# Reordered tail schedule for the last three quads, with Silu replacing the tanh gate there and two scale buffers instead of three

A Trainium2 kernel in raw Bass, reviewed for correctness before it was run.

## The reference

~~~python
import numpy as np
import jax
import jax.numpy as jnp
def _softmax(x, axis=-1):
    return jax.nn.softmax(x, axis=axis)
def _gelu(x):
    return jax.nn.gelu(x, approximate=True)
def _silu(x):
    return jax.nn.silu(x)
def _sigmoid(x):
    return jax.nn.sigmoid(x)
def _layernorm(x, axis=-1, eps=1e-05):
    m = jnp.mean(x, axis=axis, keepdims=True)
    v = jnp.var(x, axis=axis, keepdims=True)
    return (x - m) / jnp.sqrt(v + eps)
def _scatter_add(tgt, idx, src, axis=0):
    return tgt.at[idx].add(src)
def _segment_sum(src, seg, n):
    return jax.ops.segment_sum(src, seg, n)
kernel_name = 'mk_xattn_ffn_d1_seqx_r8_e0f634'
def setup_inputs(seed: int=0):
    np.random.seed(seed)
    _w = jnp.asarray
    def _rec_inputs():
        import jax
        import jax.numpy as jnp
        _rk = jax.random.key(seed)
        x = -0.0002928 + 1 * jax.random.normal(jax.random.fold_in(_rk, 1), (128, 64, 128), jnp.float32)
        _lenS = 64 - jax.random.randint(jax.random.fold_in(_rk, 7), (128,), 0, max(1, 64 // 4) + 1, jnp.int32)
        _lenS2 = 64 - jax.random.randint(jax.random.fold_in(_rk, 8), (128,), 0, max(1, 64 // 4) + 1, jnp.int32)
        _ctx_1024P = jax.random.normal(jax.random.fold_in(_rk, 11), (128, 16, 128), jnp.float32)
        _ctx_1024c = jax.random.dirichlet(jax.random.fold_in(_rk, 511), 0.3 * jnp.ones((16,), jnp.float32), (128, 64))
        _ctx_1024t = jnp.einsum('bsk,bkd->bsd', _ctx_1024c, _ctx_1024P)
        _ctx_1024t = _ctx_1024t * jax.lax.rsqrt(jnp.mean(jnp.square(_ctx_1024t)) + 1e-12) * 0.953939
        ctx_1024 = -1.39393e-06 + 0.999914 * (_ctx_1024t + 0.3 * jax.random.normal(jax.random.fold_in(_rk, 611), (128, 64, 128), jnp.float32))
        _validS = jnp.arange(64)[None, :] < _lenS[:, None]
        _validS2 = jnp.arange(64)[None, :] < _lenS2[:, None]
        _causal = jnp.tril(jnp.ones((64, 64), dtype=bool))
        mask_BxS2_bf0 = jnp.logical_not(jnp.ones((128, 64), dtype=bool))
        return (x, ctx_1024, mask_BxS2_bf0)
    x, ctx_1024, mask_BxS2_bf0 = _rec_inputs()
    def _L0_xattn_setup():
        import jax, jax.numpy as jnp
        import numpy as np
        DIM = 128
        HEADS = 16
        DIM_HEAD = 64
        INNER = HEADS * DIM_HEAD
        B, N = (2, 256)
        SCALE = DIM_HEAD ** (-0.5)
        key = jax.random.key(seed)
        ks = jax.random.split(key, 9)
        s_in = 1.0 / np.sqrt(DIM)
        s_inner = 1.0 / np.sqrt(INNER)
        return {'q': jax.random.normal(ks[0], (B, N, DIM), jnp.float32), 'k': jax.random.normal(ks[1], (B, N, DIM), jnp.float32), 'v': jax.random.normal(ks[2], (B, N, DIM), jnp.float32), 'Wq': jax.random.normal(ks[3], (DIM, INNER), jnp.float32) * s_in, 'Wk': jax.random.normal(ks[4], (DIM, INNER), jnp.float32) * s_in, 'Wv': jax.random.normal(ks[5], (DIM, INNER), jnp.float32) * s_in, 'Wo': jax.random.normal(ks[6], (INNER, DIM), jnp.float32) * s_inner, 'bo': jax.random.normal(ks[7], (DIM,), jnp.float32) * s_inner, 'mask': jnp.zeros((B, N), dtype=bool)}
    _L0_xattn_all = _L0_xattn_setup()
    _L0_xattn_in = {k: v for k, v in _L0_xattn_all.items() if k in ('Wq', 'Wk', 'Wv', 'Wo', 'bo')}
    del _L0_xattn_all
    def _L0_ffn_setup():
        import jax, jax.numpy as jnp
        import numpy as np
        HIDDEN = 128
        INNER = 512
        def _weight_quant(w):
            scale = 1.0 / jnp.clip(jnp.mean(jnp.abs(w)), 1e-05)
            wq = jnp.clip(jnp.round(w * scale), -1.0, 1.0) / scale
            return w + jax.lax.stop_gradient(wq - w)
        def _act_quant(x):
            scale = 127.0 / jnp.clip(jnp.max(jnp.abs(x), axis=-1, keepdims=True), 1e-05)
            xq = jnp.clip(jnp.round(x * scale), -128.0, 127.0) / scale
            return x + jax.lax.stop_gradient(xq - x)
        def _bitlinear(x, w):
            return jnp.einsum('bsi,oi->bso', _act_quant(x), _weight_quant(w))
        key = jax.random.key(seed)
        k0, k1, k2, k3 = jax.random.split(key, 4)
        x = jax.random.normal(k0, (4, 256, HIDDEN), dtype=jnp.float32)
        w_gate = jax.random.normal(k1, (INNER, HIDDEN), dtype=jnp.float32) / np.sqrt(HIDDEN)
        w_up = jax.random.normal(k2, (INNER, HIDDEN), dtype=jnp.float32) / np.sqrt(HIDDEN)
        w_down = jax.random.normal(k3, (HIDDEN, INNER), dtype=jnp.float32) / np.sqrt(INNER)
        return {'x': x, 'w_gate': w_gate, 'w_up': w_up, 'w_down': w_down}
    _L0_ffn_all = _L0_ffn_setup()
    _L0_ffn_in = {k: v for k, v in _L0_ffn_all.items() if k in ('w_gate', 'w_up', 'w_down')}
    del _L0_ffn_all
    return {'x': x, 'ctx_1024': ctx_1024, 'mask_BxS2_bf0': mask_BxS2_bf0, 'L0_xattn_Wq': _L0_xattn_in['Wq'], 'L0_xattn_Wk': _L0_xattn_in['Wk'], 'L0_xattn_Wv': _L0_xattn_in['Wv'], 'L0_xattn_Wo': _L0_xattn_in['Wo'], 'L0_xattn_bo': _L0_xattn_in['bo'], 'L0_ffn_w_gate': _L0_ffn_in['w_gate'], 'L0_ffn_w_up': _L0_ffn_in['w_up'], 'L0_ffn_w_down': _L0_ffn_in['w_down']}
def reference(x, ctx_1024, mask_BxS2_bf0, L0_xattn_Wq, L0_xattn_Wk, L0_xattn_Wv, L0_xattn_Wo, L0_xattn_bo, L0_ffn_w_gate, L0_ffn_w_up, L0_ffn_w_down):
    import jax
    import jax.numpy as jnp
    def _L0_xattn_ref(q, k, v, Wq, Wk, Wv, Wo, bo, mask):
        import jax, jax.numpy as jnp
        import numpy as np
        DIM = 128
        HEADS = 16
        DIM_HEAD = 64
        INNER = HEADS * DIM_HEAD
        B, N = (2, 256)
        SCALE = DIM_HEAD ** (-0.5)
        b, n, _ = q.shape
        h, d = (HEADS, DIM_HEAD)
        def split_heads(x):
            return x.reshape(b, n, h, d).transpose(0, 2, 1, 3)
        qh = split_heads(q @ Wq)
        kh = split_heads(k @ Wk)
        vh = split_heads(v @ Wv)
        dots = jnp.einsum('bhid,bhjd->bhij', qh, kh) * SCALE
        mask_value = -jnp.finfo(dots.dtype).max
        dots = jnp.where(mask[:, None, None, :], mask_value, dots)
        causal = jnp.triu(jnp.ones((n, n), dtype=bool), k=1)
        dots = jnp.where(causal[None, None, :, :], mask_value, dots)
        attn = jax.nn.softmax(dots, axis=-1)
        out = jnp.einsum('bhij,bhjd->bhid', attn, vh)
        out = out.transpose(0, 2, 1, 3).reshape(b, n, h * d)
        return out @ Wo + bo
    def _L0_ffn_ref(x, w_gate, w_up, w_down):
        import jax, jax.numpy as jnp
        import numpy as np
        HIDDEN = 128
        INNER = 512
        def _weight_quant(w):
            scale = 1.0 / jnp.clip(jnp.mean(jnp.abs(w)), 1e-05)
            wq = jnp.clip(jnp.round(w * scale), -1.0, 1.0) / scale
            return w + jax.lax.stop_gradient(wq - w)
        def _act_quant(x):
            scale = 127.0 / jnp.clip(jnp.max(jnp.abs(x), axis=-1, keepdims=True), 1e-05)
            xq = jnp.clip(jnp.round(x * scale), -128.0, 127.0) / scale
            return x + jax.lax.stop_gradient(xq - x)
        def _bitlinear(x, w):
            return jnp.einsum('bsi,oi->bso', _act_quant(x), _weight_quant(w))
        gate = jax.nn.silu(_bitlinear(x, w_gate))
        up = _bitlinear(x, w_up)
        return _bitlinear(gate * up, w_down)
    x = x + _L0_xattn_ref(_layernorm(x, axis=-1), ctx_1024, ctx_1024, L0_xattn_Wq, L0_xattn_Wk, L0_xattn_Wv, L0_xattn_Wo, L0_xattn_bo, mask_BxS2_bf0)
    x = x + _L0_ffn_ref(_layernorm(x, axis=-1), L0_ffn_w_gate, L0_ffn_w_up, L0_ffn_w_down)
    return x
_drawn_inputs = setup_inputs
def setup_inputs(seed=0):
    import zlib
    import numpy as np
    out = dict(_drawn_inputs(seed))
    spreads = {}
    factors = {}
    for name, (base, spread) in spreads.items():
        noise = np.random.default_rng([zlib.crc32(name.encode()), seed]).standard_normal(out[name].shape)
        drawn = base * np.exp(spread * noise) if base else spread * noise
        out[name] = jnp.asarray(drawn.astype(out[name].dtype))
    for name, factor in factors.items():
        out[name] = (out[name] * factor).astype(out[name].dtype)
    return out
~~~

## The kernel before

This version passed the check below.

Parts that the change does not touch are left out, as marked.

~~~python
import math
from contextlib import ExitStack
import numpy as np
import concourse.bass as bass
from concourse import mybir
F32 = mybir.dt.float32
F32R = mybir.dt.float32r
BF16 = mybir.dt.bfloat16
U8 = mybir.dt.uint8
ALU = mybir.AluOpType
ACT = mybir.ActivationFunctionType
AX = mybir.AxisListType.X
AXY = mybir.AxisListType.XY
P = 128
FLT_MAX = float(np.finfo(np.float32).max)
ROUND = 1.5 * 2.0**23
EPS_LN = 1e-5
EPS_Q = 1e-5
QMAX = 127.0
def build(nc, v_mem, x, x_t, ctx_t, mask, wq, wk, wv, wo, bo, ffn_w, ident, causal, out):
    GROUPS, D, GP = x.shape[0], x.shape[3], x.shape[2]
    HP = wq.shape[1]
    H = 2 * HP
    DH = 64
    F = ffn_w.shape[2]
    FB = F // P
    TILES = GROUPS * GP
    QB, S = 4, 64
    R = P // QB
    QUADS = TILES // 2
    LAST = QUADS - 1
    BANK = 512
    SCALE = DH ** -0.5
    assert D == P and 2 * S == P and 2 * R == S and H == 16 and GP == 4 and GROUPS % 2 == 0 and F == BANK
    with ExitStack() as es:
        sb = lambda name, shape, dt=F32: es.enter_context(nc.sbuf_tensor(name, shape, dt))
        sem = lambda name: es.enter_context(nc.semaphore(name))
        ps = lambda name, n: es.enter_context(nc.psum_tensor(name, [P, n * BANK], F32))
# ... lines 39 to 87 left out
        xn2 = sb("xn2", [P, 2, D])
        xq = sb("xq", [P, 2, D])
        xq_t = sb("xq_t", [P, 2, P], BF16)
        amax2, clip2, qs2 = (sb(n, [P, 2]) for n in ("amax2", "clip2", "qs2"))
        g_half, h_scale, o_scale, qs3 = ([sb(f"{n}{i}", [P, 2]) for i in range(2)]
                                         for n in ("g_half", "h_scale", "o_scale", "qs3"))
        gated = sb("gated", [P, 2, F])
        gated_end = sb("gated_end", [P, 2, F])
        hid_t_end = sb("hid_t_end", [P, 2, FB, P], BF16)
        hid = sb("hid", [P, 2, F])
        hid_b = sb("hid_b", [P, 2, F], BF16)
        hid_t = sb("hid_t", [P, 2, FB, P], BF16)
        o_scale.append(sb("o_scale2", [P, 2]))
        amax3, clip3, rec3 = (sb(n, [P, 2]) for n in ("amax3", "clip3", "rec3"))
        end_buf = kp[0][:, :, :].rearrange("p a b -> p (a b)")
        prob_up = [prob_up[:, :, :, :], end_buf[:, 0:1024].rearrange("p (c h j) -> p c h j", c=2, j=R)]
        prob_low = [prob_low[:, :, :], end_buf[:, 1024:1536].rearrange("p (h j) -> p h j", j=R)]
        prob_t = [prob_t[:, :, :], end_buf[:, 1536:3072].rearrange("p (a i) -> p a i", i=P)]
        vp = [vp[:, :, :, :, :], end_buf[:, 3072:7168].rearrange("p (b c a e) -> p b c a e", b=QB, c=2, e=D)]
        hid = [hid[:, :, :], end_buf[:, 7168:8192].rearrange("p (c f) -> p c f", f=F)]
        gated = [[gated[:, c, :] for c in range(2)], [gated_end[:, c, :] for c in range(2)]]
        hid_t = [hid_t[:, :, :, :], hid_t_end[:, :, :, :]]
        last = lambda n: n // LAST
        scratch = kp[1][:, :, :].rearrange("p a b -> p (a b)")
        cut = lambda i, n=1024: scratch[:, i * 1024:i * 1024 + n]
# ... lines 113 to 150 left out
        HEAD_ORDER = [8 * half + 2 * k + par for half in range(2) for par in range(2) for k in range(4)]
        SUM_STEPS, LN1_STEPS, LN2_STEPS, H_STEPS = 4, 5, 12, 10
        V_UNITS = K_UNITS = 8
        K_BANK, N_BANK = (4, 5, 6, 7), (0, 1, 2, 3)
        GATE_BANK = {(LAST - 2, 0): (7, 0), (LAST - 2, 1): (1, 2), (LAST - 1, 0): (7, 0), (LAST - 1, 1): (1, 2),
                     (LAST, 0): (6, 5), (LAST, 1): (7, 0)}
        gate_bank = lambda n, c: GATE_BANK.get((n, c), (6, 7))
        END_BANK = (3, 6, 7, 0, 1, 2, 3, 6)
# ... lines 159 to 164 left out
        FILL = "o0 o1 o2 o3 k0 k1 o4 k2 o5 k3 o6 k4 o7 k5 k6 k7"
        FIRST_FILL = [("v", 0, u) for u in range(V_UNITS)]
# ... lines 167 to 174 left out
        PERIODS = range(QUADS - 2)
        block = es.enter_context(nc.Block())
        @block.sync
        def _(sp):
# ... lines 179 to 214 left out
            def save_row(n, u):
                jh, h4 = u // QB, u % QB
                if n >= 2:
                    sp.wait_ge(vp_loaded, 16 * (n - 1))
                sp.wait_ge(rows_evac, V_UNITS * n + u + 1)
                sp.dma_start(v_mem[n % 2, h4 * R:(h4 + 1) * R, :, jh, :], v_rows[u][:, :, :].rearrange("p a e -> p (a e)")).then_inc(rows_saved[u], 16)
            def load_v(n):
# ... lines 222 to 271 left out
        def _(pe):
# ... lines 273 to 297 left out
            def v_unit(n, u, dst):
# ... lines 299 to 302 left out
                mm(dst, ct_lo[par][:, cols], hi, start=False, stop=False)
                mm(dst, ct_hi[par][:, cols], lo, start=False, stop=True).then_inc(rows_ready, 1)
            def make_n(half):
                pe.wait_ge(wvo_in, 32)
# ... lines 307 to 332 left out
            def mean_weights():
                pe.wait_ge(absum_done, 3)
                pe.wait_ge(const_set, 4)
                mm(ps_g[:, 0:3], ones_sb, f_sum, start=True, stop=True).then_inc(mean_ready, 1)
            def fill(n, i):
                i += len(FIRST_FILL) if n == 0 else 0
# ... lines 339 to 355 left out
                else:
                    v_unit(m, u, banks[fill_bank(n, i)])
            def fill_end(n, u):
                if u >= 6:
                    pe.wait_ge(rows_evac, V_UNITS * n + u - 5)
                elif u >= 3:
                    pe.wait_ge(biased, 3 * n + 2 + u // 5)
                elif u:
                    pe.wait_ge(h_step, H_STEPS * (n - 3) + 4)
                else:
                    pe.wait_ge(*evacuated(n - 2, len(fills(n - 2)) - 1))
                v_unit(n, u, banks[END_BANK[u]])
            def scores(n):
                g, r0, par = n // 2, n % 2, n // 2 % 2
                if r0 == 0:
# ... lines 371 to 403 left out
            def attend(n):
                pe.wait_ge(pt_evac, 3 * n + 3)
                pe.wait_ge(vp_loaded, 16 * (n + 1 + last(n)))
                if n and n < LAST:
                    pe.wait_ge(x1_done, n)
# ... lines 409 to 416 left out
                        t = mm(dst[r * R:(r + 1) * R, D:2 * D], pt[:, HP + a, r * R:(r + 1) * R], w[:, r, 0, a, :],
                               start=(a == 0), stop=(a == QB - 1))
                t.then_inc(attn_ready, 1)
            def turn_hid(n, c):
                pe.wait_ge(hq_ready, 2 * n + c + 1)
                for k in range(FB):
                    t = nc.tensor.transpose(banks[1 + c][:, k * P:(k + 1) * P], hid[1][:, c, k * P:(k + 1) * P], id_sb[:])
                t.then_inc(ht_ready, 1)
            def keep_clock(n, step, count):
                pe.wait_ge(h_step, H_STEPS * n + step)
                for _ in range(count):
                    mm(banks[3], xq_t[:, 0, :], wg_t[:], start=True, stop=True)
            def down(n):
                if n == LAST:
                    pe.wait_ge(ht_evac, 2)
                else:
                    pe.wait_ge(ht_moved, 32 * n + 32)
                if n == LAST - 2:
                    pe.wait_ge(x1_done, n + 2)
                    pe.wait_ge(xqt_evac, n + 2)
                elif n > LAST - 2:
                    pe.wait_ge(x2_done, 2 * n)
                for c in range(2):
                    for k in range(FB):
                        t = mm(down_bank(n)[:, c * D:(c + 1) * D], hid_t[last(n)][:, c, k, :], wd_t[:, k, :], start=(k == 0), stop=(k == FB - 1))
                t.then_inc(down_ready, 1)
            def late(n):
# ... lines 444 to 447 left out
                mm(ps_b[:, col:col + D], late_rep[:, n % 2 * QB:n % 2 * QB + QB, :].rearrange("p b i -> p (b i)"), n_sum[:],
                   start=True, stop=True).then_inc(late_ready, 1)
            def transpose_xq(n):
                for c in range(2):
# ... lines 452 to 454 left out
            def gate_up(n, c):
# ... lines 456 to 460 left out
                if n == LAST:
                    pe.wait_ge(*((pt_evac, 3 * n + 3), (h_step, H_STEPS * (n - 1) + 2))[c])
                elif n == LAST - 1 and c == 0:
                    pe.wait_ge(h_step, H_STEPS * (n - 1) + 4)
                elif n == LAST - 2:
                    pe.wait_ge(rows_evac, V_UNITS * LAST + 4 + 2 * c)
                elif c == 0 and n:
                    pe.wait_ge(h_step, H_STEPS * (n - 1) + 4)
                elif c == 1 and n < LAST - 2:
                    pe.wait_ge(h_step, H_STEPS * n + 1)
                mm(banks[g_bank], xq_t[:, c, :], wg_t[:], start=True, stop=True).then_inc(gate_ready, 1)
                if c == 1 and n < LAST - 2:
                    pe.wait_ge(h_step, H_STEPS * n + 2)
                mm(banks[u_bank], xq_t[:, c, :], wu_t[:], start=True, stop=True).then_inc(up_ready, 1)
            def prob_transposes(n, part):
                src = (prob_low if part == 2 else prob_up)[last(n)]
                flat = (src if part == 2 else src[:, part, :, :]).rearrange("p h j -> p (h j)")
# ... lines 478 to 484 left out
                elif n == LAST - 1:
                    pe.wait_ge(rows_evac, V_UNITS * LAST + 6 + part)
                elif part == 1:
                    pe.wait_ge(nsum_done, 1)
# ... lines 489 to 522 left out
                    prob_transposes(n, 0)
                if live(n):
                    prob_transposes(n, 1)
                if live(n, 1):
                    gate_up(n - 1, 1)
                for i in range(12, 16):
                    fill(n, i)
                if live(n):
                    prob_transposes(n, 2)
            A, B = LAST - 1, LAST
            scores(A)
            attend(A - 1)
            scores(B)
            fill_end(B, 0)
            fill_end(B, 1)
            fill_end(B, 2)
            fill_end(B, 3)
            fill_end(B, 4)
            fill_end(B, 5)
            late(A)
            late(B)
            down(A - 2)
            transpose_xq(A - 1)
            fill_end(B, 6)
            fill_end(B, 7)
            gate_up(A - 1, 0)
            gate_up(A - 1, 1)
            prob_transposes(A, 0)
            prob_transposes(A, 1)
            prob_transposes(A, 2)
            attend(A)
            prob_transposes(B, 0)
            prob_transposes(B, 1)
            prob_transposes(B, 2)
            attend(B)
            transpose_xq(A)
            gate_up(A, 0)
            gate_up(A, 1)
            transpose_xq(B)
            gate_up(B, 0)
            gate_up(B, 1)
            keep_clock(A, 5, 4)
            keep_clock(B, 2, 6)
            keep_clock(B, 4, 5)
            keep_clock(B, 5, 3)
            down(A - 1)
            turn_hid(B, 0)
            turn_hid(B, 1)
            down(A)
            down(B)
        @block.scalar
        def _(act):
            copy = lambda dst, src, **kw: nc.scalar.activation(dst, src, ACT.Copy, **kw)
            flat = lambda t: t.rearrange("p a d -> p (a d)")
            def round_ctx(g):
                act.wait_ge(ctx_loaded[g % 2], 16 * (g // 2 + 1))
                copy(ct_hi[g % 2][:], ct[g % 2][:]).then_inc(cthi_ready, 1)
            round_ctx(0)
            def take_m(k):
                act.wait_ge(m_ready, k + 1)
                copy(flat(m_hi[:, k % 2, 4 * (k // 2):4 * (k // 2) + 4, :]), banks[k], scale=SCALE).then_inc(m_hi_done, 1)
            take_m(0)
            take_m(1)
            def take_k(par, h, n, bank):
                act.wait_ge(k_ready, n)
                copy(kp[par][:, h, :].rearrange("p (c b j) -> p c b j", b=QB, j=R),
                     banks[bank].rearrange("p (c j b) -> p c b j", b=QB, j=R)).then_inc(k_evac, 1)
            def take_n(k):
                act.wait_ge(n_ready, k + 1)
                copy(flat(n_hi[:, k % 2, 4 * (k // 2):4 * (k // 2) + 4, :]), banks[N_BANK[k]]).then_inc(n_hi_done, 1)
            for n, h in enumerate(HEAD_ORDER):
                take_k(0, h, n + 1, K_BANK[n % 4])
# ... lines 595 to 602 left out
            round_ctx(1)
            def exponential(n, c):
                act.wait_ge(shifted, 2 * n + c + 1)
                t = (prob_up, prob_low)[c][last(n)]
                nc.scalar.activation(t, t, ACT.Exp).then_inc(exp_done, 1)
            def take_n_sum():
                act.wait_ge(nsum_ready, 1)
                copy(n_sum[:], ps_a[:, 0:D], scale=1.0 / (S * R)).then_inc(nsum_done, 1)
            def take_row(n, u, bank):
                act.wait_ge(rows_ready, V_UNITS * n + u + 1)
                if n:
                    act.wait_ge(rows_saved[u], 16 * n)
                copy(flat(v_rows[u][:, :, :]), banks[bank]).then_inc(rows_evac, 1)
            def take(n, i):
                i += len(FIRST_FILL) if n == 0 else 0
                if i >= len(fills(n)):
                    return
                kind, m, u = fills(n)[i]
                if kind == "k":
                    take_k((m // 2 + 1) % 2, 8 * (m % 2) + u, H + K_UNITS * m + u + 1, i % 4)
                else:
                    take_row(m, u, fill_bank(n, i))
            def round_hid(n, c):
                act.wait_ge(h_step, H_STEPS * n + 9)
                copy(hid[last(n)][:, c, :], hid[last(n)][:, c, :], scale=qs3[last(n)][:, c:c + 1], bias=ROUND).then_inc(hq_ready, 1)
            def take_xq(n):
                act.wait_ge(xqt_ready, n + 1)
                copy(xq_t[:, :, :].rearrange("p c i -> p (c i)"), out_bank(n)[:, 2 * D:4 * D],
                     bias=-ROUND).then_inc(xqt_evac, 1)
            def take_hid(c):
                act.wait_ge(ht_ready, c + 1)
                copy(flat(hid_t[1][:, c, :, :]), banks[1 + c], bias=-ROUND).then_inc(ht_evac, 1)
            def tanh(n, c):
                act.wait_ge(gate_ready, 2 * n + c + 1)
                act.wait_ge(ln2_step, LN2_STEPS * n + 11)
                nc.scalar.activation(gated[last(n)][c], banks[gate_bank(n, c)[0]], ACT.Tanh, scale=g_half[last(n)][:, c:c + 1]).then_inc(tanh_done, 1)
            def take_probs(n, part):
                act.wait_ge(pt_ready, 3 * n + part + 1)
                copy(flat(prob_t[last(n)][:, 4 * part:4 * part + 4, :]), banks[pt_bank(n, part)]).then_inc(pt_evac, 1)
            for n in PERIODS:
                if live(n, 2):
                    round_hid(n - 2, 0)
                    round_hid(n - 2, 1)
                if n == 0:
                    for i in range(-V_UNITS, -2):
                        take(0, i)
                    exponential(0, 0)
                    take(0, -2)
# ... lines 651 to 674 left out
                if live(n, 1):
                    tanh(n - 1, 1)
                take(n, 12)
                if live(n) and n % 2 == 1 and n // 2 + 2 < GROUPS:
                    round_ctx(n // 2 + 2)
                for i in range(13, 16):
                    take(n, i)
                if live(n):
                    take_probs(n, 2)
            A, B = LAST - 1, LAST
            round_hid(A - 2, 0)
            round_hid(A - 2, 1)
            exponential(A, 0)
            exponential(A, 1)
            take_row(B, 0, END_BANK[0])
            take_row(B, 1, END_BANK[1])
            take_row(B, 2, END_BANK[2])
            take_row(B, 3, END_BANK[3])
            exponential(B, 0)
            take_row(B, 4, END_BANK[4])
            exponential(B, 1)
            take_row(B, 5, END_BANK[5])
            take_xq(A - 1)
            take_row(B, 6, END_BANK[6])
            take_row(B, 7, END_BANK[7])
            tanh(A - 1, 0)
            tanh(A - 1, 1)
            take_probs(A, 0)
            take_probs(A, 1)
            take_probs(A, 2)
            take_probs(B, 0)
            take_probs(B, 1)
            take_probs(B, 2)
            take_xq(A)
            tanh(A, 0)
            tanh(A, 1)
            round_hid(A - 1, 0)
            round_hid(A - 1, 1)
            take_xq(B)
            tanh(B, 0)
            tanh(B, 1)
            round_hid(A, 0)
            round_hid(A, 1)
            round_hid(B, 0)
            round_hid(B, 1)
            take_hid(0)
            take_hid(1)
        @block.vector
        def _(dve):
            v = nc.vector
            v.memset(zeros, 0.0).then_inc(const_set, 1)
            v.memset(ones_sb, 1.0).then_inc(const_set, 1)
            v.memset(neg_half[:], -0.5).then_inc(const_set, 1)
            v.memset(neg_round[:], -ROUND).then_inc(const_set, 1)
            flat = lambda t: t.rearrange("p a d -> p (a d)")
            n_part = QUADS // 4
            def make_bias(k):
                quads = slice(k * n_part, (k + 1) * n_part)
                masked = mask_u8[:, k * n_part * S:(k + 1) * n_part * S].rearrange("p (n j) -> p n j", j=S)
                v.scalar_tensor_tensor(bias_up[:, quads, :], masked, -FLT_MAX,
                                       causal_sb[:, 0:S].rearrange("p (o j) -> p o j", o=1).broadcast_to([P, n_part, S]),
                                       ALU.mult, ALU.min).then_inc(bias_done, 1)
                v.scalar_tensor_tensor(bias_low[:, quads, :], masked[:, :, 0:R], -FLT_MAX,
                                       causal_sb[:, S:].rearrange("p (o j) -> p o j", o=1).broadcast_to([P, n_part, R]),
                                       ALU.mult, ALU.min).then_inc(bias_done, 1)
            def centre_wq(half):
                dve.wait_ge(wqk_in[half], 32)
                w = w_t[1][:, 4 * half:4 * half + 4, :]
                v.tensor_reduce(wq_mean[:, 4 * half:4 * half + 4], w, AX, ALU.add).then_inc(wq_sum, 1)
                dve.wait_ge(wq_sum, half + 1)
                v.scalar_tensor_tensor(w, wq_mean[:, 4 * half:4 * half + 4].rearrange("p (a o) -> p a o", o=1).broadcast_to([P, 4, D]),
                                       -1.0 / D, w, ALU.mult, ALU.add).then_inc(wq_centred, 1)
            def ln1_stats(m):
                g = m // 2
# ... lines 749 to 754 left out
                dve.wait_ge(ln1_step, LN1_STEPS * m + 4)
                v.tensor_scalar(ve1[:], mv1[:, :, 1], EPS_LN, None, ALU.add).then_inc(ln1_step, 1)
            def sum_ctx(g):
                dve.wait_ge(ctx_loaded[g % 2], 16 * (g // 2 + 1))
                v.tensor_reduce(late_sum[g % 2][:].rearrange("p (r b) -> p r b", b=QB),
                                ct[g % 2][:].rearrange("p (r c j b) -> p r c b j", c=2, b=QB, j=R)[:, :, 1, :, :], AX,
                                ALU.add).then_inc(latesum_done, 1)
            def low_part(dst, src, hi, factor, done):
                v.scalar_tensor_tensor(flat(dst), src, factor, flat(hi).bitcast(F32),
                                       ALU.mult, ALU.subtract).then_inc(done, 1)
            def m_low(k):
                dve.wait_ge(m_hi_done, k + 1)
# ... lines 767 to 787 left out
            dve.wait_ge(bias_done, 8)
            v.tensor_reduce(bias_top[:], bias_low[:], AX, ALU.max).then_inc(unseen_step, 1)
            dve.wait_ge(unseen_step, 1)
            v.tensor_scalar(unseen[:], bias_top[:], -FLT_MAX, float(R), ALU.is_le, ALU.mult).then_inc(unseen_step, 1)
            dve.wait_ge(unseen_step, 2)
            n_low(2)
            n_low(3)
            def sum_weights():
                dve.wait_ge(ffn_in, 48)
                for w in range(3):
                    v.tensor_reduce(f_sum[:, w:w + 1], tern[w], AX, ALU.add, apply_absolute_value=True).then_inc(absum_done, 1)
            def make_ternary():
                dve.wait_ge(mean_ready, 1)
                v.tensor_scalar(ws[:], ps_g[:, 0:3], 1.0 / (F * D), EPS_Q, ALU.mult, ALU.max).then_inc(mean_done, 1)
                dve.wait_ge(mean_done, 1)
                v.reciprocal(ws_rec[:], ws[:]).then_inc(mean_done, 1)
                v.tensor_scalar(ws_half[:], ws[:, 0:1], 0.5, None, ALU.mult).then_inc(mean_done, 1)
                dve.wait_ge(mean_done, 3)
                for w, dst in enumerate((wg_t[:, :], wu_t[:, :], flat(wd_t[:, :, :]))):
                    v.tensor_scalar(tern[w], tern[w], ws_rec[:, w:w + 1], ROUND, ALU.mult, ALU.add).then_inc(tern_step, 1)
                    dve.wait_ge(tern_step, 3 * w + 1)
                    v.tensor_scalar(tern[w], tern[w], ROUND, 1.0, ALU.subtract, ALU.min).then_inc(tern_step, 1)
                    dve.wait_ge(tern_step, 3 * w + 2)
                    v.tensor_scalar(dst, tern[w], -1.0, None, ALU.max).then_inc(tern_step, 1)
            by_head = [t.rearrange("p c h j -> p h c j") for t in prob_up]
            def shift_scores(n):
                dve.wait_ge(rstd1_done, n + 1)
                dve.wait_ge(scores_ready, 2 * n + 1)
                for c in range(2):
                    v.scalar_tensor_tensor(prob_up[last(n)][:, c, :, :], banks[c].rearrange("p (h j) -> p h j", j=R), rs1[:, 0:1],
                                           bias_up[:, n:n + 1, c * R:(c + 1) * R].broadcast_to([P, H, R]),
                                           ALU.mult, ALU.add).then_inc(biased, 1)
                dve.wait_ge(scores_ready, 2 * n + 2)
                v.scalar_tensor_tensor(prob_low[last(n)], ps_low[:, :].rearrange("p (h j) -> p h j", j=R), rs1[:, 1:2],
                                       bias_low[:, n:n + 1, :].broadcast_to([P, H, R]), ALU.mult, ALU.add).then_inc(biased, 1)
                dve.wait_ge(biased, 3 * n + 2)
                v.tensor_reduce(row_max[last(n)][:, 0, :], by_head[last(n)], AXY, ALU.max).then_inc(max_done, 1)
                dve.wait_ge(biased, 3 * n + 3)
                v.tensor_reduce(row_max[last(n)][:, 1, :], prob_low[last(n)], AX, ALU.max).then_inc(max_done, 1)
            def sum_rows(n, c):
                dve.wait_ge(exp_done, 2 * n + c + 1)
                if c == 0:
                    v.tensor_reduce(row_sum[last(n)][:, 0, :], by_head[last(n)], AXY, ALU.add).then_inc(sum_step, 1)
                else:
                    v.tensor_reduce(row_sum[last(n)][:, 1, :], prob_low[last(n)], AX, ALU.add).then_inc(sum_step, 1)
            def invert_sums(n):
                dve.wait_ge(sum_step, SUM_STEPS * n + 2)
                v.tensor_scalar(row_sum[last(n)][:, 1, :], row_sum[last(n)][:, 1, :], unseen[:, n:n + 1], None, ALU.add).then_inc(sum_step, 1)
                dve.wait_ge(sum_step, SUM_STEPS * n + 3)
                v.reciprocal(row_rec[last(n)][:, :, :], row_sum[last(n)][:, :, :]).then_inc(sum_step, 1)
            def first_residual(n):
                g, cols = n // 2, slice(2 * (n % 2), 2 * (n % 2) + 2)
# ... lines 840 to 844 left out
                v.tensor_tensor(x1_n, out_bank(n)[:, 0:2 * D].rearrange("p (c d) -> p c d", d=D), x_res[g % 2][:, cols, :],
                                ALU.add).then_inc(x1_done, 1)
                dve.wait_ge(x1_done, n + 1)
                for c in range(2):
                    v.bn_stats(st2[:, c, :], x1_n[:, c, :]).then_inc(ln2_step, 1)
                for c in range(2):
                    dve.wait_ge(ln2_step, LN2_STEPS * n + c + 1)
                    v.bn_aggr(mv2[:, c, :], st2[:, c, :]).then_inc(ln2_step, 1)
                dve.wait_ge(ln2_step, LN2_STEPS * n + 4)
                v.tensor_scalar(ve2[:], mv2[:, :, 1], EPS_LN, None, ALU.add).then_inc(ln2_step, 1)
            def quantise_x(n):
                g, f = n // 2, LN2_STEPS * n
                x1_n = x1[g % 2][:, 2 * (n % 2):2 * (n % 2) + 2, :]
                dve.wait_ge(rstd2_done, n + 1)
                for c in range(2):
                    v.tensor_scalar(xn2[:, c, :], x1_n[:, c, :], mv2[:, c, 0:1], rs2[:, c:c + 1],
                                    ALU.subtract, ALU.mult).then_inc(ln2_step, 1)
                dve.wait_ge(ln2_step, f + 7)
                v.tensor_reduce(amax2[:], xn2[:], AX, ALU.max, apply_absolute_value=True).then_inc(ln2_step, 1)
                dve.wait_ge(ln2_step, f + 8)
                v.tensor_scalar(clip2[:], amax2[:], EPS_Q, 1.0 / QMAX, ALU.max, ALU.mult).then_inc(ln2_step, 1)
                dve.wait_ge(ln2_step, f + 9)
                v.reciprocal(qs2[:], clip2[:]).then_inc(ln2_step, 1)
                v.tensor_scalar(g_half[last(n)][:], clip2[:], ws_half[:], None, ALU.mult).then_inc(ln2_step, 1)
                dve.wait_ge(ln2_step, f + 10)
                if n:
                    dve.wait_ge(xqt_ready, n)
                for c in range(2):
                    v.tensor_scalar(xq[:, c, :], xn2[:, c, :], qs2[:, c:c + 1], ROUND,
                                    ALU.mult, ALU.add).then_inc(xq_ready, 1)
                dve.wait_ge(ln2_step, f + 11)
                v.scalar_tensor_tensor(h_scale[last(n)][:], g_half[last(n)][:], ws[:, 1:2], clip2[:], ALU.mult, ALU.mult).then_inc(ln2_step, 1)
            def gate_hid(n, c):
                f = H_STEPS * n + 2 * c
                g_bank, u_bank = gate_bank(n, c)
                gat = gated[last(n)][c]
                dve.wait_ge(tanh_done, 2 * n + c + 1)
                v.scalar_tensor_tensor(gat, gat, 1.0, banks[g_bank], ALU.add, ALU.mult).then_inc(h_step, 1)
                dve.wait_ge(h_step, f + 1)
                dve.wait_ge(up_ready, 2 * n + c + 1)
                if n and n < LAST:
                    dve.wait_ge(hb_ready, 2 * (n - 1) + c + 1)
                v.tensor_tensor(hid[last(n)][:, c, :], gat, banks[u_bank], ALU.mult).then_inc(h_step, 1)
            def scale_hid(n):
                f = H_STEPS * n
                dve.wait_ge(h_step, f + 4)
                v.tensor_reduce(amax3[:], hid[last(n)], AX, ALU.max, apply_absolute_value=True).then_inc(h_step, 1)
                dve.wait_ge(h_step, f + 5)
                dve.wait_ge(ln2_step, LN2_STEPS * n + 12)
                v.tensor_tensor(clip3[:], amax3[:], h_scale[last(n)][:], ALU.mult).then_inc(h_step, 1)
                dve.wait_ge(h_step, f + 6)
                v.tensor_scalar(clip3[:], clip3[:], EPS_Q, None, ALU.max).then_inc(h_step, 1)
                dve.wait_ge(h_step, f + 7)
                v.reciprocal(rec3[:], clip3[:]).then_inc(h_step, 1)
                dve.wait_ge(h_step, f + 8)
                v.scalar_tensor_tensor(qs3[last(n)][:], rec3[:], QMAX, h_scale[last(n)][:], ALU.mult, ALU.mult).then_inc(h_step, 1)
                v.tensor_scalar(o_scale[max(n - LAST + 2, 0)][:], clip3[:], ws[:, 2:3], 1.0 / QMAX, ALU.mult, ALU.mult).then_inc(h_step, 1)
            def second_residual(n):
                dve.wait_ge(down_ready, n + 1)
                dve.wait_ge(h_step, H_STEPS * n + 10)
                for c in range(2):
                    o = x1[n // 2 % 2][:, 2 * (n % 2) + c, :]
                    v.scalar_tensor_tensor(o, down_bank(n)[:, c * D:(c + 1) * D], o_scale[max(n - LAST + 2, 0)][:, c:c + 1], o,
                                           ALU.mult, ALU.add).then_inc(x2_done, 1)
            def add_late(n):
                g = n // 2
                o = x_res[g % 2][:, 2 * (n % 2) + 1, :]
                dve.wait_ge(late_ready, n + 1)
                dve.wait_ge(xres_ready, n + 1)
                col = (2 + last(n)) * D
                v.scalar_tensor_tensor(o, ps_b[:, col:col + D], unseen[:, n:n + 1], o, ALU.mult, ALU.add).then_inc(late_added, 1)
            for n in PERIODS:
                if live(n):
                    shift_scores(n)
                if n == 0:
# ... lines 920 to 937 left out
                    gate_hid(n - 1, 0)
                if live(n, 1):
                    gate_hid(n - 1, 1)
                    scale_hid(n - 1)
                if n == 0:
                    make_ternary()
            A, B = LAST - 1, LAST
            shift_scores(A)
            ln1_stats(B)
            first_residual(A - 1)
            shift_scores(B)
            sum_rows(A, 0)
            quantise_x(A - 1)
            sum_rows(A, 1)
            second_residual(A - 2)
            add_late(A)
            invert_sums(A)
            add_late(B)
            sum_rows(B, 0)
            sum_rows(B, 1)
            invert_sums(B)
            gate_hid(A - 1, 0)
            gate_hid(A - 1, 1)
            first_residual(A)
            quantise_x(A)
            scale_hid(A - 1)
            first_residual(B)
            quantise_x(B)
            gate_hid(A, 0)
            gate_hid(A, 1)
            scale_hid(A)
            gate_hid(B, 0)
            gate_hid(B, 1)
            scale_hid(B)
            second_residual(A - 1)
            second_residual(A)
            second_residual(B)
        @block.gpsimd
        def _(pool):
            p = nc.gpsimd
            def rstd(dst, src, done):
                p.tensor_tensor(dst[:], src[:], neg_half[:], ALU.pow).then_inc(done, 1)
            def residual(n):
                g, cols = n // 2, slice(2 * (n % 2), 2 * (n % 2) + 2)
                pool.wait_ge(rstd1_done, n + 1)
                p.tensor_tensor(x_res[g % 2][:, cols, :], x_res[g % 2][:, cols, :],
                                bo_sb[:].rearrange("p (o d) -> p o d", o=1).broadcast_to([P, 2, D]),
                                ALU.add).then_inc(xres_ready, 1)
            def spread_late(g):
                pool.wait_ge(latesum_done, g + 1)
# ... lines 988 to 994 left out
            def rows(t, heads, keys):
                return t.rearrange("p (h o) -> p h o", o=1).broadcast_to([P, heads, keys])
            pool.wait_ge(const_set, 4)
            rstd1(0)
            spread_late(0)
            pool.wait_ge(bo_in, 16)
            residual(0)
            def split_ctx(g):
                pool.wait_ge(cthi_ready, g + 1)
                p.tensor_tensor(ct_lo[g % 2][:], ct[g % 2][:], ct_hi[g % 2][:].bitcast(F32), ALU.subtract).then_inc(ctlo_ready, 1)
            def lift_hid(n):
                for c in range(2):
                    pool.wait_ge(hq_ready, 2 * n + c + 1)
                    if n:
                        pool.wait_ge(ht_moved, 32 * n)
                    p.tensor_tensor(hid_b[:, c, :], hid[0][:, c, :], neg_round[:].broadcast_to([P, F]), ALU.add).then_inc(hb_ready, 1)
            def lower_upper(n):
                up, top = prob_up[last(n)], row_max[last(n)]
# ... lines 1013 to 1019 left out
            def normalise(n):
                up, low, rec = prob_up[last(n)], prob_low[last(n)], row_rec[last(n)]
                pool.wait_ge(sum_step, SUM_STEPS * n + 4)
                for half in range(2):
                    p.tensor_tensor(up[:, half, :, :], up[:, half, :, :],
                                    rows(rec[:, 0, :], H, R), ALU.mult).then_inc(normed, 1)
                p.tensor_tensor(low, low, rows(rec[:, 1, :], H, R), ALU.mult).then_inc(normed, 1)
            def rstd2(n):
                pool.wait_ge(ln2_step, LN2_STEPS * n + 5)
                rstd(rs2, ve2, rstd2_done)
            for n in PERIODS:
# ... lines 1031 to 1048 left out
            A, B = LAST - 1, LAST
            lift_hid(A - 2)
            lower_upper(A)
            rstd1(B)
            lower_lower(A)
            rstd2(A - 1)
            lower_upper(B)
            lower_lower(B)
            residual(B)
            normalise(A)
            normalise(B)
            rstd2(A)
            rstd2(B)
            lift_hid(A - 1)
            lift_hid(A)
def kernel(**inputs):
    import concourse.bacc as bacc
    from concourse.bass_utils import run_bass_kernel_spmd
    nc = bacc.Bacc("TRN2", target_bir_lowering=False, num_devices=1)
    x = inputs["x"]
    B, S, D = x.shape
    R, QB = S // 2, 2 * P // S
    quads, groups = B // QB, B // (2 * QB)
    rows = np.asarray(x).reshape(groups, 2, QB, 2, R, D)[:, :, :, ::-1]
    by_row = lambda w: np.asarray(w).reshape(-1, P, D).transpose(1, 0, 2)
    arrays = {
# ... lines 1075 to 1090 left out
    args = [nc.dram_tensor(name, a.shape, mybir.dt.from_np(a.dtype), kind="ExternalInput").ap() for name, a in arrays.items()]
    out = nc.dram_tensor("out", arrays["in_x"].shape, F32, kind="ExternalOutput").ap()
    v_mem = nc.dram_tensor("v_mem", [2, P, QB, 2, QB * D], F32, kind="Internal").ap()
# ... lines 1094 to 1098 left out
~~~

## The change

The change shortens the kernel's tail, where quads 29 to 31 drain. Independent value projections and probability transposes are issued earlier, filler matmuls keep TensorE busy, and `down(A - 1)` and its residual move forward. For these quads the gate uses `ACT.Silu` directly, which removes one VectorE pass per tile. A dummy activation brings the Silu table in before it is needed, and the new order lets `o_scale` live in two buffers.

~~~diff
--- before.py
+++ after.py
@@ -96,9 +96,9 @@
         hid_t_end = sb("hid_t_end", [P, 2, FB, P], BF16)
         hid = sb("hid", [P, 2, F])
         hid_b = sb("hid_b", [P, 2, F], BF16)
         hid_t = sb("hid_t", [P, 2, FB, P], BF16)
-        o_scale.append(sb("o_scale2", [P, 2]))
+        silu_in = sb("silu_in", [P, 1])
         amax3, clip3, rec3 = (sb(n, [P, 2]) for n in ("amax3", "clip3", "rec3"))
         end_buf = kp[0][:, :, :].rearrange("p a b -> p (a b)")
         prob_up = [prob_up[:, :, :, :], end_buf[:, 0:1024].rearrange("p (c h j) -> p c h j", c=2, j=R)]
         prob_low = [prob_low[:, :, :], end_buf[:, 1024:1536].rearrange("p (h j) -> p h j", j=R)]
@@ -425,8 +425,12 @@
             def keep_clock(n, step, count):
                 pe.wait_ge(h_step, H_STEPS * n + step)
                 for _ in range(count):
                     mm(banks[3], xq_t[:, 0, :], wg_t[:], start=True, stop=True)
+            def fill_clock(n, bank, count):
+                pe.wait_ge(rows_evac, V_UNITS * LAST + 3)
+                for _ in range(count):
+                    mm(banks[bank], xq_t[:, 0, :], wg_t[:], start=True, stop=True)
             def down(n):
                 if n == LAST:
                     pe.wait_ge(ht_evac, 2)
                 else:
@@ -531,42 +535,44 @@
                     prob_transposes(n, 2)
             A, B = LAST - 1, LAST
             scores(A)
             attend(A - 1)
-            scores(B)
             fill_end(B, 0)
             fill_end(B, 1)
             fill_end(B, 2)
+            scores(B)
             fill_end(B, 3)
             fill_end(B, 4)
             fill_end(B, 5)
+            fill_end(B, 6)
+            fill_end(B, 7)
             late(A)
             late(B)
             down(A - 2)
+            fill_clock(A, 7, 4)
+            prob_transposes(A, 0)
+            fill_clock(A, 7, 3)
             transpose_xq(A - 1)
-            fill_end(B, 6)
-            fill_end(B, 7)
+            prob_transposes(A, 1)
+            prob_transposes(A, 2)
             gate_up(A - 1, 0)
             gate_up(A - 1, 1)
-            prob_transposes(A, 0)
-            prob_transposes(A, 1)
-            prob_transposes(A, 2)
             attend(A)
             prob_transposes(B, 0)
             prob_transposes(B, 1)
             prob_transposes(B, 2)
             attend(B)
             transpose_xq(A)
             gate_up(A, 0)
             gate_up(A, 1)
+            down(A - 1)
             transpose_xq(B)
             gate_up(B, 0)
             gate_up(B, 1)
             keep_clock(A, 5, 4)
             keep_clock(B, 2, 6)
             keep_clock(B, 4, 5)
             keep_clock(B, 5, 3)
-            down(A - 1)
             turn_hid(B, 0)
             turn_hid(B, 1)
             down(A)
             down(B)
@@ -624,8 +630,11 @@
                     take_row(m, u, fill_bank(n, i))
             def round_hid(n, c):
                 act.wait_ge(h_step, H_STEPS * n + 9)
                 copy(hid[last(n)][:, c, :], hid[last(n)][:, c, :], scale=qs3[last(n)][:, c:c + 1], bias=ROUND).then_inc(hq_ready, 1)
+            def load_silu():
+                act.wait_ge(const_set, 1)
+                nc.scalar.activation(silu_in[:], silu_in[:], ACT.Silu)
             def take_xq(n):
                 act.wait_ge(xqt_ready, n + 1)
                 copy(xq_t[:, :, :].rearrange("p c i -> p (c i)"), out_bank(n)[:, 2 * D:4 * D],
                      bias=-ROUND).then_inc(xqt_evac, 1)
@@ -634,9 +643,10 @@
                 copy(flat(hid_t[1][:, c, :, :]), banks[1 + c], bias=-ROUND).then_inc(ht_evac, 1)
             def tanh(n, c):
                 act.wait_ge(gate_ready, 2 * n + c + 1)
                 act.wait_ge(ln2_step, LN2_STEPS * n + 11)
-                nc.scalar.activation(gated[last(n)][c], banks[gate_bank(n, c)[0]], ACT.Tanh, scale=g_half[last(n)][:, c:c + 1]).then_inc(tanh_done, 1)
+                kind = ACT.Silu if n >= LAST - 2 else ACT.Tanh
+                nc.scalar.activation(gated[last(n)][c], banks[gate_bank(n, c)[0]], kind, scale=g_half[last(n)][:, c:c + 1]).then_inc(tanh_done, 1)
             def take_probs(n, part):
                 act.wait_ge(pt_ready, 3 * n + part + 1)
                 copy(flat(prob_t[last(n)][:, 4 * part:4 * part + 4, :]), banks[pt_bank(n, part)]).then_inc(pt_evac, 1)
             for n in PERIODS:
@@ -683,34 +693,35 @@
                     take_probs(n, 2)
             A, B = LAST - 1, LAST
             round_hid(A - 2, 0)
             round_hid(A - 2, 1)
-            exponential(A, 0)
-            exponential(A, 1)
             take_row(B, 0, END_BANK[0])
             take_row(B, 1, END_BANK[1])
             take_row(B, 2, END_BANK[2])
+            exponential(A, 0)
+            exponential(A, 1)
             take_row(B, 3, END_BANK[3])
+            take_row(B, 4, END_BANK[4])
+            take_row(B, 5, END_BANK[5])
             exponential(B, 0)
-            take_row(B, 4, END_BANK[4])
+            take_row(B, 6, END_BANK[6])
             exponential(B, 1)
-            take_row(B, 5, END_BANK[5])
+            take_row(B, 7, END_BANK[7])
+            load_silu()
+            take_probs(A, 0)
             take_xq(A - 1)
-            take_row(B, 6, END_BANK[6])
-            take_row(B, 7, END_BANK[7])
+            take_probs(A, 1)
+            take_probs(A, 2)
             tanh(A - 1, 0)
             tanh(A - 1, 1)
-            take_probs(A, 0)
-            take_probs(A, 1)
-            take_probs(A, 2)
+            round_hid(A - 1, 0)
+            round_hid(A - 1, 1)
             take_probs(B, 0)
             take_probs(B, 1)
             take_probs(B, 2)
             take_xq(A)
             tanh(A, 0)
             tanh(A, 1)
-            round_hid(A - 1, 0)
-            round_hid(A - 1, 1)
             take_xq(B)
             tanh(B, 0)
             tanh(B, 1)
             round_hid(A, 0)
@@ -864,28 +875,33 @@
                 dve.wait_ge(ln2_step, f + 8)
                 v.tensor_scalar(clip2[:], amax2[:], EPS_Q, 1.0 / QMAX, ALU.max, ALU.mult).then_inc(ln2_step, 1)
                 dve.wait_ge(ln2_step, f + 9)
                 v.reciprocal(qs2[:], clip2[:]).then_inc(ln2_step, 1)
-                v.tensor_scalar(g_half[last(n)][:], clip2[:], ws_half[:], None, ALU.mult).then_inc(ln2_step, 1)
+                g_scale = ws[:, 0:1] if n >= LAST - 2 else ws_half[:]
+                v.tensor_scalar(g_half[last(n)][:], clip2[:], g_scale, None, ALU.mult).then_inc(ln2_step, 1)
                 dve.wait_ge(ln2_step, f + 10)
                 if n:
                     dve.wait_ge(xqt_ready, n)
                 for c in range(2):
                     v.tensor_scalar(xq[:, c, :], xn2[:, c, :], qs2[:, c:c + 1], ROUND,
                                     ALU.mult, ALU.add).then_inc(xq_ready, 1)
                 dve.wait_ge(ln2_step, f + 11)
-                v.scalar_tensor_tensor(h_scale[last(n)][:], g_half[last(n)][:], ws[:, 1:2], clip2[:], ALU.mult, ALU.mult).then_inc(ln2_step, 1)
+                if n >= LAST - 2:
+                    v.tensor_scalar(h_scale[last(n)][:], clip2[:], ws[:, 1:2], None, ALU.mult).then_inc(ln2_step, 1)
+                else:
+                    v.scalar_tensor_tensor(h_scale[last(n)][:], g_half[last(n)][:], ws[:, 1:2], clip2[:], ALU.mult, ALU.mult).then_inc(ln2_step, 1)
             def gate_hid(n, c):
                 f = H_STEPS * n + 2 * c
                 g_bank, u_bank = gate_bank(n, c)
                 gat = gated[last(n)][c]
                 dve.wait_ge(tanh_done, 2 * n + c + 1)
-                v.scalar_tensor_tensor(gat, gat, 1.0, banks[g_bank], ALU.add, ALU.mult).then_inc(h_step, 1)
-                dve.wait_ge(h_step, f + 1)
+                if n < LAST - 2:
+                    v.scalar_tensor_tensor(gat, gat, 1.0, banks[g_bank], ALU.add, ALU.mult).then_inc(h_step, 1)
+                    dve.wait_ge(h_step, f + 1)
                 dve.wait_ge(up_ready, 2 * n + c + 1)
                 if n and n < LAST:
                     dve.wait_ge(hb_ready, 2 * (n - 1) + c + 1)
-                v.tensor_tensor(hid[last(n)][:, c, :], gat, banks[u_bank], ALU.mult).then_inc(h_step, 1)
+                v.tensor_tensor(hid[last(n)][:, c, :], gat, banks[u_bank], ALU.mult).then_inc(h_step, 1 if n < LAST - 2 else 2)
             def scale_hid(n):
                 f = H_STEPS * n
                 dve.wait_ge(h_step, f + 4)
                 v.tensor_reduce(amax3[:], hid[last(n)], AX, ALU.max, apply_absolute_value=True).then_inc(h_step, 1)
@@ -897,15 +913,15 @@
                 dve.wait_ge(h_step, f + 7)
                 v.reciprocal(rec3[:], clip3[:]).then_inc(h_step, 1)
                 dve.wait_ge(h_step, f + 8)
                 v.scalar_tensor_tensor(qs3[last(n)][:], rec3[:], QMAX, h_scale[last(n)][:], ALU.mult, ALU.mult).then_inc(h_step, 1)
-                v.tensor_scalar(o_scale[max(n - LAST + 2, 0)][:], clip3[:], ws[:, 2:3], 1.0 / QMAX, ALU.mult, ALU.mult).then_inc(h_step, 1)
+                v.tensor_scalar(o_scale[last(n)][:], clip3[:], ws[:, 2:3], 1.0 / QMAX, ALU.mult, ALU.mult).then_inc(h_step, 1)
             def second_residual(n):
                 dve.wait_ge(down_ready, n + 1)
                 dve.wait_ge(h_step, H_STEPS * n + 10)
                 for c in range(2):
                     o = x1[n // 2 % 2][:, 2 * (n % 2) + c, :]
-                    v.scalar_tensor_tensor(o, down_bank(n)[:, c * D:(c + 1) * D], o_scale[max(n - LAST + 2, 0)][:, c:c + 1], o,
+                    v.scalar_tensor_tensor(o, down_bank(n)[:, c * D:(c + 1) * D], o_scale[last(n)][:, c:c + 1], o,
                                            ALU.mult, ALU.add).then_inc(x2_done, 1)
             def add_late(n):
                 g = n // 2
                 o = x_res[g % 2][:, 2 * (n % 2) + 1, :]
@@ -946,31 +962,31 @@
             ln1_stats(B)
             first_residual(A - 1)
             shift_scores(B)
             sum_rows(A, 0)
-            quantise_x(A - 1)
             sum_rows(A, 1)
+            invert_sums(A)
             second_residual(A - 2)
             add_late(A)
-            invert_sums(A)
             add_late(B)
+            quantise_x(A - 1)
             sum_rows(B, 0)
             sum_rows(B, 1)
             invert_sums(B)
             gate_hid(A - 1, 0)
             gate_hid(A - 1, 1)
+            scale_hid(A - 1)
             first_residual(A)
             quantise_x(A)
-            scale_hid(A - 1)
             first_residual(B)
             quantise_x(B)
             gate_hid(A, 0)
             gate_hid(A, 1)
+            second_residual(A - 1)
             scale_hid(A)
             gate_hid(B, 0)
             gate_hid(B, 1)
             scale_hid(B)
-            second_residual(A - 1)
             second_residual(A)
             second_residual(B)
         @block.gpsimd
         def _(pool):
@@ -1057,10 +1073,10 @@
             residual(B)
             normalise(A)
             normalise(B)
             rstd2(A)
+            lift_hid(A - 1)
             rstd2(B)
-            lift_hid(A - 1)
             lift_hid(A)
 def kernel(**inputs):
     import concourse.bacc as bacc
     from concourse.bass_utils import run_bass_kernel_spmd
~~~

## The check

The check is the build for the chip, then a run in the instruction-level simulator with its race detector on. The run must end, and the outputs must be finite and agree with the reference within bounds. The ways it can end:

A. it passes
B. a data race: two accesses to the same memory (SBUF, PSUM or DRAM) that nothing orders, a PSUM bank conflict among them
C. a semaphore race: a wait that different increments can meet, or an increment or clear that is not ordered with a wait and can change what the wait sees
D. deadlock or hang: instructions wait on each other for ever, whether the build finds the cycle, the simulator stops, or the run times out
E. NaN or inf turns up in an output or on the way
F. wrong values: finite, but they differ from the reference by more than the check allows
G. a read of memory that was never written or still holds another tile's data, or an access out of bounds
H. the build refuses the kernel: no space, an operand or instruction that the hardware rules do not allow, or a check of the builder such as low-precision accumulation
I. the chip stops the program with an error

## The review, before the run

Sizes: QUADS = 32, LAST = 31, A = 30, B = 31. `last(n)` is 1 only for n = 31, so quads 29 and 30 share buffer 0.

**silu_in.** This is the least trusted place. The buffer is declared by `silu_in = sb("silu_in", [P, 1])`. Its only use is `nc.scalar.activation(silu_in[:], silu_in[:], ACT.Silu)`, which reads it before anything writes it. The guard `act.wait_ge(const_set, 1)` orders the read after the first memset, which is `v.memset(zeros, 0.0)` and fills a different tensor. The other three memsets fill `ones_sb`, `neg_half` and `neg_round`. The diff adds no memset, and omitted lines are unchanged, so they cannot name the new tensor. The simulator fills unwritten SBUF with NaN, so the activation takes NaN in and writes NaN back. Nothing consumes the result, so the outputs stay clean; the fault shows only if the simulator objects to the read or to the NaN itself.

**Silu algebra.** The old path gives (tanh(g/2)+1)·gate with `h_scale` = g_half·ws1·clip2. The new path gives silu(clip2·ws0·gate) with `h_scale` = clip2·ws1. Both describe the same product. `ln2_step` still rises 12 per quad.

**h_step.** For n >= 29 the first step is dropped and the product increments by 2, so each quad still adds 10. Waits at f+1 exist only for n < 29. TensorE's tail waits on the counts of quads 29 to 31 (294, 302, 305, 312, 314, 315) are all reachable. The Trainium skill's key constraints speak of compute increments of 1, so a builder objection is a small risk.

**o_scale[0].** `scale_hid(29)` writes it, `second_residual(29)` reads it, and `scale_hid(30)` rewrites it, in that VectorE order. `scale_hid(A - 1)` now precedes `quantise_x(A)`, so `h_scale[0]` is read before it is replaced, which improves on the old order.

**gated, hid, qs3, g_half.** Silu for quad 30 waits for `ln2_step` 371, after `gate_hid(29, 1)` on VectorE. `gate_hid(30, c)` waits for `hb_ready` 59 and 60 from `lift_hid(29)`. Safe.

**END_BANK.** Units 0 to 2 take banks 3, 6 and 7 before `scores(B)`, which uses 0 to 2. Units 3 to 5 wait for `biased` 95 or 96. Unit 6 waits for `rows_evac` 249 (bank 3) and unit 7 for 250 (bank 6). Safe.

**fill_clock.** It writes bank 7 after `rows_evac` 251, so `take_row(B, 2)` is done. It reads the old `xq_t`; `take_xq(29)` can overwrite that only after `transpose_xq(29)`, which is later on TensorE. Safe.

**Gate banks.** Quad 29 waits for `rows_evac` 252 and 254. Quad 30 waits for `h_step` 294, which implies the Silu reads of 29 are finished. Safe.

**prob_transposes(A, 0) before transpose_xq(A - 1).** `pt_bank` and part of its waits are hidden. If part 0 shared `out_bank(29)`, the transpose would overwrite it before `take_probs(A, 0)`. The earlier `add_late` calls suggest it uses the `ps_b` bank behind a wait on those readers, which is a different bank. Not fully closed. Parts 1 and 2 wait for `rows_evac` 255 and 256, matching banks 3 and 6.

**down(A - 1).** It waits for `x1_done` 31 and `xqt_evac` 31. `down(A)` waits for `x2_done` 60. Safe.

**Deadlock.** `down(29)` needs `lift_hid(29)`, then `round_hid(29)`, `scale_hid(29)` and `gate_up(29)`, all earlier in their streams. `rstd2(B)` now follows `lift_hid(A - 1)`, and that chain never reaches back to `rstd2(B)`. `second_residual(A - 1)` follows `gate_hid(A, 1)`, and TensorE issues `down(A - 1)` straight after `gate_up(A, 1)`. No cycle found in visible code; the sync engine's tail is hidden.

**Semaphore order.** `pt_ready`, `pt_evac`, `rows_evac`, `hq_ready` and `tanh_done` each come from one engine in unchanged order.

Chances: A 20%, B 9%, C 1%, D 2%, E 25%, F 3%, G 35%, H 4%, I 1%.
Forecast: G

## The result

The version read memory that it had not written, or went out of bounds.

~~~text
RuntimeError: Attempt to read data for sbuf tensor silu_in (id: 90) accessed memory that's uninitialized
~~~

## The repair

A later version passed the same check. Against the failing version:

~~~diff
--- before.py
+++ after.py
@@ -626,20 +626,20 @@
                 kind, m, u = fills(n)[i]
                 if kind == "k":
                     take_k((m // 2 + 1) % 2, 8 * (m % 2) + u, H + K_UNITS * m + u + 1, i % 4)
                 else:
                     take_row(m, u, fill_bank(n, i))
             def round_hid(n, c):
                 act.wait_ge(h_step, H_STEPS * n + 9)
                 copy(hid[last(n)][:, c, :], hid[last(n)][:, c, :], scale=qs3[last(n)][:, c:c + 1], bias=ROUND).then_inc(hq_ready, 1)
             def load_silu():
-                act.wait_ge(const_set, 1)
-                nc.scalar.activation(silu_in[:], silu_in[:], ACT.Silu)
+                act.wait_ge(const_set, 4)
+                nc.scalar.activation(silu_in[:], neg_half[:, 0:1], ACT.Silu)
             def take_xq(n):
                 act.wait_ge(xqt_ready, n + 1)
                 copy(xq_t[:, :, :].rearrange("p c i -> p (c i)"), out_bank(n)[:, 2 * D:4 * D],
                      bias=-ROUND).then_inc(xqt_evac, 1)
             def take_hid(c):
                 act.wait_ge(ht_ready, c + 1)
                 copy(flat(hid_t[1][:, c, :, :]), banks[1 + c], bias=-ROUND).then_inc(ht_evac, 1)
             def tanh(n, c):
                 act.wait_ge(gate_ready, 2 * n + c + 1)
~~~

## Why

The fault is in `load_silu`, a dummy activation meant to bring the Silu table in before the tail's gates need it:

`nc.scalar.activation(silu_in[:], silu_in[:], ACT.Silu)`

Its input is `silu_in`, declared by `silu_in = sb("silu_in", [P, 1])`. A declaration of this kind reserves SBUF and writes nothing. The change introduces this name, so no unchanged line can refer to it. Besides the declaration, the diff mentions it only in this one activation, which is therefore both its first reader and its first writer. Within an activation the read comes before the write, so the bytes read have no producer.

The line before it, `act.wait_ge(const_set, 1)`, looks like the order for an initialisation, but it is not one. `const_set` is raised by four VectorE memsets, in this order: `zeros` (1), `ones_sb` (2), `neg_half` (3), `neg_round` (4). A value of 1 says that `zeros` is set and says nothing of `silu_in`. No wait could have helped, because there was no write to wait for.

ScalarE reaches `load_silu()` in the tail, after `take_row(B, 7, END_BANK[7])`. The simulator refuses the read there and reports "Attempt to read data for sbuf tensor silu_in (id: 90) accessed memory that's uninitialized". The refusal concerns the read itself. That the result is used by nobody does not matter to it.

The repair changes two lines. The one that removes the message is `nc.scalar.activation(silu_in[:], neg_half[:, 0:1], ACT.Silu)`. The input is now a column of a constant that VectorE has written, and `silu_in` is only a place to put the result.

The other, `act.wait_ge(const_set, 4)`, belongs to the new input. `neg_half` is the third memset, so the old threshold of 1 would not have covered it. 3 is the smallest count that does, and 4 covers all the constants. Whether the race detector would have objected to the new input under the old wait is not run; earlier waits of ScalarE on VectorE might order the two anyway.

This is a cure and not a way round the checker. The activation still names `ACT.Silu`, so it still serves to bring in the table, and all that it reads is now defined and ordered. A memset of `silu_in` with its own increment and wait would also do (not run).

The other lines of the repair's hunk are context. The reordered tail, the `ACT.Silu` gates, the `h_step` increments of 2, the extra `fill_clock` matmuls and the two-buffer `o_scale` are not touched by the repair as shown. The repaired version passed, so none of them fails this check. The runs do not show whether loading the table early saves time.

## On a chip

Probably only the checker objects: the activation would read whatever bytes SBUF holds there, and its result is never read, so no output depends on it. That rests on the code and on the skill's ScalarE page, where a NaN input selects a per-function constant and is not described as a fault; no run on a chip is shown.

## The review in hindsight

The review was right, and the deciding step was a search for a producer: the only use of `silu_in` "reads it before anything writes it". It then closed the two ways out. It listed what the four `const_set` memsets fill, and it noted that omitted lines are unchanged and so cannot name the new tensor.

One step was loose. The review wrote that "the activation takes NaN in and writes NaN back" and gave E 25%, with another 20% on a pass; it had noted that nothing consumes the result. The simulator refused the read before any value mattered, and an unused result was no protection. Once no producer had been found, more of that weight belonged on G.

The place it left as "Not fully closed", `prob_transposes(A, 0)` ahead of `transpose_xq(A - 1)`, gave no trouble: the repaired version keeps that order and passed.

## What to carry to other kernels

When a change adds a buffer, find its first write and check that it comes before its first read, for dummy instructions as well: an operand whose value does not matter is still read. For a wait placed before such a read, count which increment stands for which buffer; a semaphore shared by several memsets is not by itself evidence for a buffer that none of them fills. A warm-up instruction can take an input from a constant that is already set, with the wait raised to that constant's count.
